# A change to a kernel

A Trainium2 kernel in raw Bass. Each change is traced through the code before it is run; then its result is given, and at the end why.

## The inputs

From the reference program:

~~~python
kernel_name = 'mk_adj_resnorm_d4_adj_r2_6f4469'
~~~

The reference program's inputs, by name, type and shape:

~~~text
x: float32 [8, 1024, 128]
adj: int32 [8, 1024, 1024]
L0_gnn_W: float32 [256, 128]
L0_gnn_b: float32 [128]
L1_gnn_W: float32 [128, 128]
L1_gnn_b: float32 [128]
L1_gnn_a: float32 [256]
L2_gnn_W: float32 [128, 128]
L2_gnn_a: float32 [256, 1]
L3_gnn_att_W: float32 [128, 128]
L3_gnn_W0: float32 [128, 128]
L3_gnn_b0: float32 [128]
L3_gnn_W1: float32 [128, 128]
L3_gnn_b1: float32 [128]
~~~

## The kernel

This version passes the check below. Parts that the changes do not touch are left out, as marked.

~~~python
import concourse.bass as bass
from concourse import mybir
from contextlib import ExitStack
F32 = mybir.dt.float32
BF16 = mybir.dt.bfloat16
F32R = mybir.dt.float32r
I32 = mybir.dt.int32
U32 = mybir.dt.uint32
ALU = mybir.AluOpType
ACT = mybir.ActivationFunctionType
AX = mybir.AxisListType
P = 128
SAMPLES = 25
NEG_SLOPE = 0.2
EPS = 1e-5
GROUP = 4
PARTS = 3
HALF = 4
RING = 3
LOWEST = -3.0e38
MASKED = 1000.0
GATHERED = 20
GATHERED_FIRST = 13
PICKED = SAMPLES - GATHERED
PICKED_FIRST = SAMPLES - GATHERED_FIRST
X_PARTS = 2
CHUNKS = 2
RSQRT_GUESS = float(0x5f3759df)
class Signal:
    def __init__(self, ctx, nc, name, per, unit=1, ahead=0, first=None):
        self.sem = ctx.enter_context(nc.semaphore(name))
        self.per, self.unit, self.ahead = per, unit, ahead
        self.extra = 0 if first is None else first - per
    def at(self, b, k):
        extra = 0 if isinstance(b, int) and b == 0 else self.extra
        return b * (self.per * self.unit) + (k + self.ahead + extra) * self.unit
    def raised_by(self, instruction):
        return instruction.then_inc(self.sem, self.unit)
class Steps:
    def __init__(self, eng):
        self.settle = eng.drain
    def done(self, instruction):
        pass
    def link(self, instruction):
        self.settle()
FIRST_TILES = 12
FIRST_POOL = {3: 0, 7: 1, 11: 2, 15: 3, 19: 4, 23: 5}
FIRST_LISTS = 16
FIRST_FEEDS = {13: 0, 17: 1}
ATTENTION_PICKS = {2: 4, 4: 5, 6: 6}
FEED_PLACE = {0: 0, 1: 1, 2: 2, 3: 7}
FEED = {0: (1, 2), 1: (1, 3), 2: (2, 0), 3: (2, 1)}
SIDE = {"layer 0": [("keys", 1, 1)],
        "gat 1": [("members", 1, 1)],
        "gat 1 heads": [("keys", 1, 2), ("pool", 1, 0)],
        "gat 2": [("members", 1, 2)],
        "gat 2 heads": [("keys", 1, 3), ("pool", 1, 1)],
        "attention": [("members", 1, 3), ("pool", 1, 2)],
        "steps": [("pool", 1, 3), ("keys", 2, 0), ("members", 2, 0), ("pool", 1, 4)],
        "last step": [("pool", 1, 5)],
        "end": [("pool", 1, 6), ("pool", 1, 7)]}
def gathered_slots(b):
    return GATHERED_FIRST if isinstance(b, int) and b == 0 else GATHERED
def picked_slots(b):
    return SAMPLES - gathered_slots(b)
def tops(b):
    return -(-gathered_slots(b) // 8) * 8
def ring_tiles(i, tiles):
    return len(range(i, tiles, RING))
def exists(b, ahead, graphs, in_loop):
    return in_loop or b + ahead < graphs
def build_graph_layers(nc, x, adj, w0, b0, w1, b1, a1, w2, a2, watt, w3a, b3a, w3b, b3b, out):
    B, N, C = x.shape
    T = N // P
    PAIRS = T // 2
    G = N // GROUP
    GP = P // GROUP
    LOOPED = B - 2
    TOP = tops(1)
    assert C == P and T == 2 * HALF and LOOPED % 2 == 0
    x_rows = x.rearrange("b n c -> (b n) c")
    x_tiles = x.rearrange("b (t p) c -> b p t c", p=P)
    out_tiles = out.rearrange("b (t p) c -> b p t c", p=P)
    adj_tiles = adj.rearrange("b (t p) m -> b t p m", p=P)
    with ExitStack() as ctx:
        def sb(name, shape, dt=F32):
            return ctx.enter_context(nc.sbuf_tensor(name, shape, dt))
        def ps(name, shape, dt=F32):
            return ctx.enter_context(nc.psum_tensor(name, shape, dt))
        def signal(name, per, unit=1, ahead=0, first=None):
            return Signal(ctx, nc, name, per, unit, ahead, first)
        ident = sb("ident", [P, P])
        ident_bf = sb("ident_bf", [P, P], BF16)
# ... lines 94 to 116 left out
        degree = [sb(f"degree{i}", [P, T]) for i in range(2)]
        isolated = [sb(f"isolated{i}", [P, T]) for i in range(2)]
        connected = [sb(f"connected{i}", [P, T]) for i in range(2)]
        pool_floor = [sb(f"pool_floor{i}", [P, T]) for i in range(2)]
        keys = sb("keys", [P, 2, G])
        top_keys = sb("top_keys", [P, 2, TOP])
        top_int = sb("top_int", [P, 2, TOP], I32)
        top_base = sb("top_base", [P, 2, TOP], I32)
        top_bit = sb("top_bit", [P, GROUP, 2, TOP], I32)
        members = sb("members", [P, 2, GROUP, TOP])
        top_members = sb("top_members", [P, 2, TOP])
        missing = sb("missing", [P, 2, GATHERED])
        row_base = sb("row_base", [P, 1])
        row_f = sb("row_f", [P, 2, GATHERED])
        rows = sb("rows", [P, T, GATHERED], U32)
        gathered = sb("gathered", [P, RING, GATHERED * C])
        running = [sb(f"running{h}", [P, T, N // 2], BF16) for h in range(2)]
        hot = [sb(f"hot{c}", [P, T // CHUNKS, N // 2], F32R) for c in range(CHUNKS)]
        x_parts = [sb(f"x_part{i}", [P, T, C], F32R) for i in range(X_PARTS)]
        best_t = sb("best_t", [P, N])
        pooled = sb("pooled", [P, T, C])
        xs = [sb(f"xs{i}", [P, T, C]) for i in range(2)]
        xt = sb("xt", [P, N])
        row_gain = sb("row_gain", [P, N])
        queries = row_gain
        work = sb("work", [P, 3, N])
# ... lines 143 to 177 left out
        offset = sb("offset", [P, T])
        spare = ps("spare", [P, 512])
        turn = spare[:, :].bitcast(BF16).rearrange("p (j n) -> p j n", j=T)
        packed = ps("packed", [P, 2, G])
        big = ps("big", [P, 4 * 512])
# ... lines 183 to 190 left out
        count_psum = signal("count_psum", 2 * T)
        count_taken = signal("count_taken", 2 * T)
        hot_ready = signal("hot_ready", 2 * PICKED * CHUNKS, first=2 * PICKED_FIRST * CHUNKS)
        hot_used = signal("hot_used", 2 * PICKED * CHUNKS, first=2 * PICKED_FIRST * CHUNKS)
        pick_maxed = signal("pick_maxed", 2 * PICKED, first=2 * PICKED_FIRST)
        weights = ctx.enter_context(nc.semaphore("weights"))
        consts = ctx.enter_context(nc.semaphore("consts"))
        counting = ctx.enter_context(nc.semaphore("counting"))
        reps_ready = ctx.enter_context(nc.semaphore("reps_ready"))
        setup_psum = ctx.enter_context(nc.semaphore("setup_psum"))
        setup_done = ctx.enter_context(nc.semaphore("setup_done"))
# ... lines 202 to 213 left out
        gathers_begun = ctx.enter_context(nc.semaphore("gathers_begun"))
        loads_begun = ctx.enter_context(nc.semaphore("loads_begun"))
# ... lines 216 to 254 left out
        N_CONST = 9 + GROUP
# ... lines 256 to 264 left out
        WEIGHTS_IN = 16 * len(loads)
        @block.sync
        def _(sp):
            def load_adj(b, t, freed=None, count=None):
                source = adj_tiles[b, t]
                if freed is not None:
                    sp.wait_ge(freed.sem, count)
                    sp.sem_inc(loads_begun, 1)
                adj_loaded[t % 2].raised_by(sp.dma_start(adj_in[:, t % 2, :], source))
            def load_next(b, t):
                load_adj(b, t, adj_converted, adj_converted.at(b, t - 1))
            def load_x(b, slot):
                if not (isinstance(b, int) and b < 2):
                    sp.wait_ge(out_stored.sem, out_stored.at(b - 1, 0))
                sp.dma_start(xs[slot][:, :, :], x_tiles[b]).then_inc(x_loaded[slot].sem, 16)
# ... lines 280 to 319 left out
        def _(pool):
            nc.gpsimd.memset(ident[:, :], 0.0).then_inc(consts, 1)
            nc.gpsimd.memset(pack_w[:, :], 0.0).then_inc(consts, 1)
            nc.gpsimd.memset(minus_one[:, :], -1.0).then_inc(consts, 1)
            nc.gpsimd.iota(group_key_i, pattern=[[-(1 << GROUP), G]], base=G << GROUP,
                           channel_multiplier=0).then_inc(consts, 1)
            pool.wait_ge(consts, 4)
            nc.gpsimd.affine_select(out=ident[:, :], in_=ident[:, :], compare_op=ALU.not_equal, fill=1.0,
                                    base=0, pattern=[[-1, P]], channel_multiplier=1).then_inc(consts, 1)
            for bit in range(GROUP):
                nc.gpsimd.affine_select(out=pack_w[:, :], in_=pack_w[:, :], compare_op=ALU.not_equal,
                                        fill=float(1 << bit), base=bit, pattern=[[GROUP, GP]],
                                        channel_multiplier=-1).then_inc(consts, 1)
                pool.wait_ge(consts, 6 + bit)
# ... lines 334 to 346 left out
            def gather(b, t):
                if t % 2 == 0:
                    pool.wait_ge(rows_ready.sem, rows_ready.at(b, t // 2 + 1))
                if t >= RING:
                    pool.wait_ge(rows_pooled.sem, rows_pooled.at(b, t - RING + 1))
                elif not (isinstance(b, int) and b == 0):
                    before = max(range(t, T, RING))
                    pool.wait_ge(rows_pooled.sem, rows_pooled.at(b, before + 1 - T))
# ... lines 355 to 365 left out
        def _(act):
            def convert(b, slot, pair, graph, place):
                for t in (2 * pair, 2 * pair + 1):
                    act.wait_ge(adj_loaded[t % 2].sem, adj_loaded[t % 2].at(graph, place + 1))
                    adj_converted.raised_by(nc.scalar.activation(
                        adj_bf[:, t % 2, :], adj_in[:, t % 2, :], ACT.Copy,
                        accum_out=degree[slot][:, t:t + 1]))
            def narrow(b, t, place):
                act.wait_ge(adj_loaded[t % 2].sem, adj_loaded[t % 2].at(b, place + t // 2 + 1))
                if t >= 2:
                    act.wait_ge(logits_psum.sem, logits_psum.at(b, t - 1))
                adj_narrowed.raised_by(nc.scalar.activation(
                    adj_less_1[:, t % 2, :], adj_in[:, t % 2, :], ACT.Identity, bias=minus_one[:, 0:1]))
            def take_turned(b, slot, t):
                act.wait_ge(adj_turned.sem, adj_turned.at(b, t + 1))
                adj_t_ready.raised_by(nc.scalar.copy(adj_t[slot][:, :, t * P:(t + 1) * P], turn[:, :, :]))
            def take_count(b, h, j):
                act.wait_ge(count_psum.sem, count_psum.at(b, T * h + j + 1))
                if j == 0 and not (isinstance(b, int) and b == 0):
                    act.wait_ge(hot_ready.sem, hot_ready.at(b, (h - 1) * PICKED * CHUNKS))
                count_taken.raised_by(nc.scalar.copy(running[h][:, j, :], spare[:, :]))
            def feed(b, slot, layer, part, in_loop):
                ahead, pair = FEED[layer]
                if exists(b, ahead, B, in_loop):
                    if part == 0:
                        convert(b + ahead, (slot + ahead) % 2, pair, b, FEED_PLACE[layer])
                    else:
                        for t in (2 * pair, 2 * pair + 1):
                            take_turned(b + ahead, (slot + ahead) % 2, t)
            def take_xt(b, layer):
                if layer == 0 and not (isinstance(b, int) and b == 0):
                    act.wait_ge(x_normed.sem, x_normed.at(b, 0))
                for h in range(2):
                    act.wait_ge(x_turned.sem, x_turned.at(b, 2 * layer + h + 1))
                    xt_ready.raised_by(nc.scalar.activation(xt[:, halves[h]], low[:, halves[h]], ACT.Copy,
                                                            accum_out=x_sum[:, h:h + 1]))
            def norm_half(b, slot, layer):
                act.wait_ge(norm_scale.sem, norm_scale.at(b, layer + 1))
                for t in range(T // 2, T):
                    if layer == 3 and t == T - 1:
                        act.wait_ge(x_normed.sem, x_normed.at(b, 4))
                    last = nc.scalar.activation(xs[slot][:, t, :], xs[slot][:, t, :], ACT.Identity,
                                                scale=rstd[:, t:t + 1], bias=offset[:, t:t + 1])
                x_normed2.raised_by(last)
            def take_xw(b, step, src):
                for h in range(2):
                    tiles = slice(HALF * h, HALF * h + HALF)
                    act.wait_ge(xw_psum.sem, xw_psum.at(b, 2 * step + h + 1))
                    xw_ready.raised_by(nc.scalar.copy(values[:, tiles, 0:C], src[:, tiles, :]))
            def gat(b, slot, layer, in_loop):
                l = layer - 1
# ... lines 417 to 425 left out
                act.wait_ge(sum_psum.sem, sum_psum.at(b, layer))
                sum_ready.raised_by(nc.scalar.copy(value_sum[:, 0:C], side[0:1, 512:512 + C]))
                act.wait_ge(value_gain_ready.sem, value_gain_ready.at(b, layer))
                for t in range(T):
                    if t % HALF == 0:
                        act.wait_ge(z_psum.sem, z_psum.at(b, 2 * l + t // HALF + 1))
                    last = nc.scalar.activation(values[:, t, 0:C], high_t[:, t, :], ACT.Copy,
                                                scale=values[:, t, C:C + 1])
                z_ready.raised_by(last)
                feed(b, slot, layer, 0, in_loop)
                if layer == 2 and exists(b, 1, B, in_loop):
                    for j in range(T):
                        take_count(b + 1, 1, j)
# ... lines 439 to 493 left out
            def first_feed(b, pair):
                convert(b, b, pair, 0, b * T // 2 + pair - FIRST_TILES // 2)
                for t in (2 * pair, 2 * pair + 1):
                    take_turned(b, b, t)
            act.wait_ge(consts, N_CONST)
            att_tanh.raised_by(nc.scalar.copy(ident_bf[:, :], ident[:, :]))
            nc.scalar.mul(ident_masked[:, :], ident[:, :], MASKED)
            nc.scalar.copy(group_key[:, :], group_key_i).then_inc(setup_done, 1)
            for pair in range(3):
                first_feed(0, pair)
# ... lines 504 to 530 left out
        def _(pe):
            def turn_adj(b, slot, t):
                pe.wait_ge(adj_converted.sem, adj_converted.at(b, t + 1))
                if not (isinstance(b, int) and b == 0 and t == 0):
                    pe.wait_ge(adj_t_ready.sem, adj_t_ready.at(b, t))
                for j in range(T):
                    last = nc.tensor.transpose(turn[:, j, :], adj_bf[:, t % 2, j * P:(j + 1) * P], ident_bf[:, :])
                adj_turned.raised_by(last)
            def pack(b, slot, pair):
                if not (isinstance(b, int) and b == 0 and pair == 0):
                    pe.wait_ge(packed_read.sem, packed_read.at(b, pair))
                for t in (2 * pair, 2 * pair + 1):
                    pe.wait_ge(adj_t_ready.sem, adj_t_ready.at(b, t + 1))
                    for j in range(T):
                        last = nc.tensor.matmul(packed[:, t % 2, j * GP:(j + 1) * GP],
                                                adj_t[slot][:, j, t * P:(t + 1) * P], pack_w[:, :],
                                                start=True, stop=True)
                packed_ready.raised_by(last)
            def spare_counted(b, h):
                pe.wait_ge(count_taken.sem, count_taken.at(b, T * h + T))
            def spare_maxed(b, q):
                pe.wait_ge(pick_maxed.sem, pick_maxed.at(b, q + 1))
            def spare_turned(b, t):
                pe.wait_ge(adj_t_ready.sem, adj_t_ready.at(b, t + 1))
            def count(b, slot, h, j):
                if j:
                    pe.wait_ge(count_taken.sem, count_taken.at(b, T * h + j))
                    nc.tensor.matmul(spare[:, :], count_rest[:, :], adj_t[slot][:, j - 1, halves[h]], start=False,
                                     stop=False, skip_group_check=True)
                count_psum.raised_by(nc.tensor.matmul(spare[:, :], count_through[:, :], adj_t[slot][:, j, halves[h]],
                                                      start=(j == 0), stop=(j == T - 1), skip_group_check=True))
            def pick(b, q):
                if q == 0:
                    pe.wait_ge(x_split.sem, x_split.at(b, 1))
                per = T // CHUNKS
                for c in range(CHUNKS):
                    pe.wait_ge(hot_ready.sem, hot_ready.at(b, CHUNKS * q + c + 1))
                    for j in range(per):
                        m = per * c + j
                        for part in range(X_PARTS):
                            last = nc.tensor.matmul(spare[:, :], x_parts[part][:, m, :], hot[c][:, j, :],
                                                    start=(m == 0 and part == 0),
                                                    stop=(m == T - 1 and part == X_PARTS - 1))
                    hot_used.raised_by(last)
            def feed_pair(b, slot, pair):
                turn_adj(b, slot, 2 * pair)
                turn_adj(b, slot, 2 * pair + 1)
                pack(b, slot, pair)
            def feed(b, slot, layer, in_loop):
                ahead, pair = FEED[layer]
                if exists(b, ahead, B, in_loop):
                    feed_pair(b + ahead, (slot + ahead) % 2, pair)
            def add_bias(dst, i):
                for h in range(2):
                    nc.tensor.matmul(dst[:, HALF * h:HALF * h + HALF, :], ones_bf[:, :],
                                     bias_parts[:, i, :, :].to_broadcast([PARTS, HALF, P]),
                                     start=True, stop=False, skip_group_check=True)
            def project(dst, w, tiles, biased):
                for t in tiles:
                    last = nc.tensor.matmul(dst[:, t, :], xt[:, t * P:(t + 1) * P], w, start=not biased,
                                            stop=True, skip_group_check=True)
                return last
            def turn_x(b, slot, layer):
                for h in range(2):
                    if layer:
                        half_normed = (x_normed, x_normed2)[h]
                        pe.wait_ge(half_normed.sem, half_normed.at(b, layer))
                    for t in range(HALF * h, HALF * h + HALF):
                        last = nc.tensor.transpose(low[:, t * P:(t + 1) * P], xs[slot][:, t, :], ident[:, :])
                    x_turned.raised_by(last)
            def gat(b, slot, layer, in_loop):
# ... lines 602 to 616 left out
                for h in range(2):
                    last = nc.tensor.matmul(side[0:1, 512:512 + C], x_sum[:, h:h + 1], w, start=(h == 0),
                                            stop=(l == 1 and h == 1))
                if l == 0:
                    last = nc.tensor.matmul(side[0:1, 512:512 + C], n_nodes[:, :], b1_row[:, :], start=False,
# ... lines 622 to 624 left out
                if l == 0:
                    add_bias(high_t, 1)
                z_psum.raised_by(project(high_t, w, range(HALF), l == 0))
                z_psum.raised_by(project(high_t, w, range(HALF, T), l == 0))
                if exists(b, 1, B, in_loop):
                    if layer == 1:
                        spare_turned(b + 1, 5)
                        pick(b + 1, 0)
                    else:
                        spare_maxed(b + 1, 1)
                        pick(b + 1, 2)
                        spare_maxed(b + 1, 2)
                pe.wait_ge(row_gain_ready.sem, row_gain_ready.at(b, layer))
                pe.wait_ge(sum_ready.sem, sum_ready.at(b, layer))
                for t in range(T):
                    if t == HALF:
                        pe.wait_ge(z_ready.sem, z_ready.at(b, layer))
                    nc.tensor.matmul(heads[:, t, 0:C + 1], iso_row[:, t * P:(t + 1) * P], value_sum[:, :],
                                     start=(t % 2 == 0), stop=False, skip_group_check=True)
                for j in range(T):
                    pe.wait_ge(gat_probs.sem, gat_probs.at(b, l * T + j + 1))
                    for t in range(T):
                        last = nc.tensor.matmul(heads[:, t, 0:C + 1], probs_t[:, j, t * P:(t + 1) * P],
                                                values[:, j, :], start=False, stop=(j == T - 1),
                                                skip_group_check=True)
                        if j == T - 1 and t % 2 == 1:
                            gat_heads.raised_by(last)
                    if layer == 2 and exists(b, 1, B, in_loop):
                        count(b + 1, 1 - slot, 1, j)
                if layer == 1:
                    if exists(b, 1, B, in_loop):
                        spare_maxed(b + 1, 0)
                        feed(b, slot, layer, in_loop)
                        spare_turned(b + 1, T - 1)
                        pick(b + 1, 1)
                elif exists(b, 1, B, in_loop):
                    spare_counted(b + 1, 1)
                    feed(b, slot, layer, in_loop)
                    if exists(b, 2, B, in_loop):
                        spare_turned(b + 2, 1)
                    pick(b + 1, 3)
            def graph(b, slot, in_loop):
                pe.wait_ge(x_loaded[slot].sem, x_loaded[slot].at(b, 2 - slot))
                if not (isinstance(b, int) and b == 0):
                    pe.wait_ge(att_tanh.sem, att_tanh.at(b, 0))
                turn_x(b, slot, 0)
# ... lines 671 to 678 left out
                for h in range(2):
# ... lines 680 to 688 left out
                    sage_psum.raised_by(last)
                if exists(b, 1, B, in_loop):
                    spare_counted(b + 1, 0)
                    feed(b, slot, 0, in_loop)
                pe.wait_ge(iso_ready.sem, iso_ready.at(b, 1))
# ... lines 694 to 702 left out
                for h in range(2):
                    xw_psum.raised_by(project(low_t, w3_sb[0][:, :], range(HALF * h, HALF * h + HALF), True))
                pe.wait_ge(q_ready.sem, q_ready.at(b, 1))
                pe.wait_ge(xw_ready.sem, xw_ready.at(b, 2))
                def first_step(h, tiles):
                    for m in tiles:
                        last = nc.tensor.matmul(low[:, halves[h]], values[:, m, 0:C], probs_t[:, m, halves[h]],
                                                start=(m == 0), stop=(m == T - 1))
                    return last
                for t in range(T + 2):
# ... lines 713 to 727 left out
                        first_step(0, range(2 * (t - T), 2 * (t - T) + 2))
                    if t >= 2:
                        pe.wait_ge(diag_ready.sem, diag_ready.at(b, t - 1))
                        if t >= 3:
                            pe.wait_ge(att_t_ready.sem, att_t_ready.at(b, t - 2))
                        for m in range(T):
                            last = nc.tensor.matmul(side_t[:, m, :], work[:, (t - 2) % 3, m * P:(m + 1) * P],
                                                    recip_diag[:, t % 2, :], start=True, stop=True)
                        att_turned.raised_by(last)
                    if t in ATTENTION_PICKS and exists(b, 1, B, in_loop):
                        spare_maxed(b + 1, ATTENTION_PICKS[t] - 1)
                        pick(b + 1, ATTENTION_PICKS[t])
                att_heads.raised_by(first_step(0, range(4, T)))
                pe.wait_ge(att_t_ready.sem, att_t_ready.at(b, T))
                att_heads.raised_by(first_step(1, range(T)))
                if exists(b, 1, B, in_loop):
                    spare_maxed(b + 1, 6)
                    pick(b + 1, 7)
                add_bias(high_t, 3)
                for h in range(2):
                    pe.wait_ge(att_tanh.sem, att_tanh.at(b, h + 1))
                    xw_psum.raised_by(project(high_t, w3_sb[1][:, :], range(HALF * h, HALF * h + HALF), True))
                if exists(b, 1, B, in_loop):
                    spare_maxed(b + 1, 7)
                    pick(b + 1, 8)
                pe.wait_ge(xw_ready.sem, xw_ready.at(b, 4))
                for t in range(T):
                    for m in range(T):
                        last = nc.tensor.matmul(low_t[:, t, :], probs_t[:, m, t * P:(t + 1) * P], values[:, m, 0:C],
                                                start=(m == 0), stop=(m == T - 1))
                    if t % HALF == HALF - 1:
                        att_heads.raised_by(last)
                if exists(b, 1, B, in_loop):
                    spare_maxed(b + 1, 8)
                    feed(b, slot, 3, in_loop)
                    if exists(b, 2, B, in_loop):
                        spare_turned(b + 2, 3)
                    pick(b + 1, 9)
                    if exists(b, 2, B, in_loop):
                        spare_maxed(b + 1, 9)
                        for j in range(T):
                            count(b + 2, slot, 0, j)
            pe.wait_ge(consts, N_CONST)
            pe.wait_ge(setup_done, 1)
            for pair in range(3):
                feed_pair(0, 0, pair)
            pe.wait_ge(weights, WEIGHTS_IN)
            pe.wait_ge(reps_ready, 1)
            for l in range(2):
# ... lines 777 to 786 left out
                                            gat_arep[l][:, h, :], start=True, stop=True)
            last.then_inc(setup_psum, 1)
            pe.wait_ge(setup_done, 3)
            spare_turned(0, 5)
            for j in range(T):
                count(0, 0, 0, j)
            spare_counted(0, 0)
            feed_pair(0, 0, 3)
            spare_turned(0, T - 1)
            for j in range(T):
                count(0, 0, 1, j)
            spare_counted(0, 1)
            for q in range(2 * PICKED_FIRST):
                if q:
                    spare_maxed(0, q - 1)
                pick(0, q)
                if q in FIRST_FEEDS:
                    spare_maxed(0, q)
                    feed_pair(1, 1, FIRST_FEEDS[q])
                    spare_turned(1, 2 * FIRST_FEEDS[q] + 1)
            spare_maxed(0, 2 * PICKED_FIRST - 1)
            for j in range(T):
                count(1, 1, 0, j)
            with pe.Fori(0, LOOPED // 2) as two:
                graph(two * 2, 0, True)
# ... lines 812 to 815 left out
        def _(dve):
            steps = Steps(dve)
            done, settle, link = steps.done, steps.settle, steps.link
            def bc(ap, shape):
                return ap.to_broadcast(shape)
            def top_lists(dst, src, count):
                for k in range(0, count, 8):
                    if k:
                        for i in range(2):
                            done(nc.vector.match_replace(out=src[i], in_to_replace=dst[:, i, k - 8:k],
                                                         in_values=src[i], imm_value=0.0))
                        settle()
                    for i in range(2):
                        done(nc.vector.max(dst[:, i, k:k + 8], src[i]))
                    settle()
            def find_keys(b, slot, pair):
# ... lines 832 to 837 left out
                for i in range(2):
                    done(nc.vector.scalar_tensor_tensor(out=keys[:, i, :], in0=packed[:, i, :], scalar=0.0,
                                                        in1=group_key[:, :], op0=ALU.is_gt, op1=ALU.mult))
                settle()
                packed_read.raised_by(nc.vector.tensor_tensor(keys[:, :, :], keys[:, :, :], packed[:, :, :], ALU.add))
                settle()
                top_lists(top_keys, [keys[:, i, :] for i in range(2)], tops(b))
            def find_members(b, slot, pair):
                two = slice(2 * pair, 2 * pair + 2)
                k, n = tops(b), gathered_slots(b)
                link(nc.vector.tensor_copy(top_int[:, :, 0:k], top_keys[:, :, 0:k]))
                done(nc.vector.tensor_scalar(top_base[:, :, 0:k], top_int[:, :, 0:k], GROUP, 2,
                                             ALU.logical_shift_right, ALU.logical_shift_left))
                for bit in range(GROUP):
                    done(nc.vector.tensor_scalar(top_bit[:, bit, :, 0:k], top_int[:, :, 0:k], bit, 1,
                                                 ALU.logical_shift_right, ALU.bitwise_and))
                settle()
                for bit in range(GROUP):
                    done(nc.vector.scalar_tensor_tensor(out=members[:, :, bit, 0:k], in0=top_base[:, :, 0:k],
                                                        scalar=float(bit), in1=top_bit[:, bit, :, 0:k],
                                                        op0=ALU.subtract, op1=ALU.mult))
                settle()
                top_lists(top_members, [members[:, i, :, 0:k] for i in range(2)], k)
                first = top_members[:, :, 0:n]
                link(nc.vector.scalar_tensor_tensor(out=missing[:, :, 0:n], in0=first, scalar=0.0,
# ... lines 863 to 871 left out
            def pool_tile(b, slot, t):
                ring = rows_gathered[t % RING]
                n = gathered_slots(b)
                dve.wait_ge(ring.sem, ring.at(b, (t // RING + 1) * n))
                if t == 0 and not (isinstance(b, int) and b == 0):
                    dve.wait_ge(pooled_turned.sem, pooled_turned.at(b, 0))
                link(nc.vector.tensor_reduce(
                    pooled[:, t, :], gathered[:, t % RING, 0:n * C].rearrange("p (k c) -> p c k", k=n), AX.X, ALU.max))
                rows_pooled.raised_by(nc.vector.tensor_scalar(
                    pooled[:, t, :], pooled[:, t, :], connected[slot][:, t:t + 1], pool_floor[slot][:, t:t + 1],
                    ALU.mult, ALU.max))
            def side_work(b, slot, place, in_loop):
                stages = {"keys": find_keys, "members": find_members, "pool": pool_tile}
                for stage, ahead, i in SIDE[place]:
                    if exists(b, ahead, B, in_loop):
                        stages[stage](b + ahead, (slot + ahead) % 2, i)
            def split_x(b, slot):
                dve.wait_ge(x_loaded[slot].sem, x_loaded[slot].at(b, 2 - slot))
                if not (isinstance(b, int) and b == 0):
                    dve.wait_ge(hot_used.sem, hot_used.at(b, 0))
                link(nc.vector.tensor_copy(x_parts[0][:, :, :], xs[slot][:, :, :]))
                x_split.raised_by(nc.vector.tensor_tensor(x_parts[1][:, :, :], xs[slot][:, :, :],
                                                          x_parts[0][:, :, :].bitcast(F32), ALU.subtract))
            def make_hot(b, q):
                h, s = divmod(q, picked_slots(b))
                per = T // CHUNKS
                for c in range(CHUNKS):
                    dve.wait_ge(count_taken.sem, count_taken.at(b, T * h + per * (c + 1)))
                    if q or not (isinstance(b, int) and b == 0):
                        dve.wait_ge(hot_used.sem, hot_used.at(b, CHUNKS * (q - 1) + c + 1))
                    hot_ready.raised_by(nc.vector.tensor_scalar(
                        hot[c][:, :, :], running[h][:, per * c:per * (c + 1), :],
                        float(2 * (gathered_slots(b) + s) + 1), None, ALU.is_equal))
            def max_pick(b, q):
                h, s = divmod(q, picked_slots(b))
                settle()
                dve.wait_ge(hot_used.sem, hot_used.at(b, CHUNKS * (q + 1)))
                if s == 0:
                    pick_maxed.raised_by(nc.vector.tensor_copy(best_t[:, halves[h]], spare[:, :]))
                else:
                    pick_maxed.raised_by(nc.vector.tensor_tensor(best_t[:, halves[h]], best_t[:, halves[h]],
                                                                 spare[:, :], ALU.max))
            def half_stats(slot, h):
                for t in range(HALF * h, HALF * h + HALF):
                    done(nc.vector.bn_stats(stats[:, t, :], xs[slot][:, t, :]))
            def layer_norm(slot):
                settle()
                for t in range(T):
                    done(nc.vector.bn_aggr(moments[:, t, :], stats[:, t, :]))
                settle()
                link(nc.vector.tensor_scalar(spread[:, :], moments[:, :, 1], EPS, None, ALU.add))
                link(nc.vector.tensor_scalar(guess[:, :], spread[:, :].bitcast(I32), 1, None,
                                             ALU.logical_shift_right))
                link(nc.vector.tensor_scalar(rstd[:, :].bitcast(I32), guess[:, :], -1.0, RSQRT_GUESS,
                                             ALU.mult, ALU.add))
                for _ in range(3):
                    link(nc.vector.tensor_tensor(error[:, :], rstd[:, :], rstd[:, :], ALU.mult))
                    link(nc.vector.scalar_tensor_tensor(out=error[:, :], in0=error[:, :], scalar=-0.5,
                                                        in1=spread[:, :], op0=ALU.mult, op1=ALU.mult))
                    link(nc.vector.scalar_tensor_tensor(out=rstd[:, :], in0=error[:, :], scalar=1.5,
                                                        in1=rstd[:, :], op0=ALU.add, op1=ALU.mult))
                norm_scale.raised_by(nc.vector.scalar_tensor_tensor(
                    out=offset[:, :], in0=moments[:, :, 0], scalar=-1.0, in1=rstd[:, :],
                    op0=ALU.mult, op1=ALU.mult))
                for t in range(T // 2):
                    last = nc.vector.tensor_scalar(xs[slot][:, t, :], xs[slot][:, t, :], moments[:, t, 0:1],
                                                   rstd[:, t:t + 1], ALU.subtract, ALU.mult)
                x_normed.raised_by(last)
            def gat(b, slot, layer, in_loop):
                picks = exists(b, 1, B, in_loop)
                if picks and layer == 1:
                    split_x(b + 1, 1 - slot)
                    make_hot(b + 1, 0)
                elif picks:
                    max_pick(b + 1, 1)
                    make_hot(b + 1, 2)
                side_work(b, slot, f"gat {layer}", in_loop)
                l = layer - 1
# ... lines 950 to 963 left out
                shifts_ready.raised_by(nc.vector.tensor_scalar(col_shift[:, :], crest[:, :], NEG_SLOPE - 1.0, None,
                                                               ALU.mult))
                dve.wait_ge(row_gain_ready.sem, row_gain_ready.at(b, layer))
                for j in range(T):
                    gat_probs.raised_by(nc.vector.scalar_tensor_tensor(
                        out=probs_t[:, j, :], in0=row_gain[:, :], scalar=col_gain[:, j:j + 1],
                        in1=adj_t[slot][:, j, :], op0=ALU.max, op1=ALU.mult))
                if picks:
                    max_pick(b + 1, 2 * layer - 2)
                    make_hot(b + 1, 2 * layer - 1)
                side_work(b, slot, f"gat {layer} heads", in_loop)
                for t in range(0, T, 2):
                    dve.wait_ge(gat_heads.sem, gat_heads.at(b, (l * T + t) // 2 + 1))
                    gat_recip.raised_by(nc.vector.reciprocal(recip[:, t:t + 2], heads[:, t:t + 2, C]))
                for h in range(2):
                    tiles = slice(4 * h, 4 * h + 4)
                    dve.wait_ge(elu_ready.sem, elu_ready.at(b, 2 * l + h + 1))
                    link(nc.vector.scalar_tensor_tensor(out=xs[slot][:, tiles, :], in0=relu_part[:, tiles, :],
                                                        scalar=-1.0, in1=xs[slot][:, tiles, :],
                                                        op0=ALU.add, op1=ALU.add))
                    link(nc.vector.scalar_tensor_tensor(out=xs[slot][:, tiles, :], in0=exp_part[:, tiles, :],
                                                        scalar=1.0, in1=xs[slot][:, tiles, :],
                                                        op0=ALU.min, op1=ALU.add))
                    half_stats(slot, h)
                layer_norm(slot)
            def graph(b, slot, in_loop):
# ... lines 990 to 1002 left out
                gat(b, slot, 2, in_loop)
                picks = exists(b, 1, B, in_loop)
                if picks:
                    max_pick(b + 1, 3)
                    make_hot(b + 1, 4)
                side_work(b, slot, "attention", in_loop)
                for t in range(T + 1):
                    if t < T:
                        dve.wait_ge(logits_psum.sem, logits_psum.at(b, t + 1))
                        row_max.raised_by(nc.vector.tensor_reduce(neg_max[:, t:t + 1], (low, high)[t % 2], AX.X,
                                                                  ALU.max, negate=True))
                    if t >= 1:
                        dve.wait_ge(att_exp.sem, att_exp.at(b, t))
                        link(nc.vector.reciprocal(recip[:, t - 1:t], row_sum[:, t - 1:t]))
                        if t >= 3:
                            dve.wait_ge(att_turned.sem, att_turned.at(b, t - 2))
                        diag_ready.raised_by(nc.vector.tensor_scalar(
                            recip_diag[:, (t + 1) % 2, :], ident[:, :], recip[:, t - 1:t], None, ALU.mult))
                    if picks and t - 1 in ATTENTION_PICKS:
                        max_pick(b + 1, ATTENTION_PICKS[t - 1])
                        make_hot(b + 1, ATTENTION_PICKS[t - 1] + 1)
                side_work(b, slot, "steps", in_loop)
                if picks:
                    max_pick(b + 1, 7)
                    make_hot(b + 1, 8)
                side_work(b, slot, "last step", in_loop)
                if picks:
                    max_pick(b + 1, 8)
                    make_hot(b + 1, 9)
                for h in range(2):
                    dve.wait_ge(att_tanh.sem, att_tanh.at(b, 2 + h + 1))
                    link(nc.vector.tensor_tensor(
                        flat[:, halves[h]], flat[:, halves[h]],
                        head[:, HALF * h:HALF * h + HALF, :].rearrange("p t c -> p (t c)"), ALU.add))
                    half_stats(slot, h)
                layer_norm(slot)
                if picks:
                    max_pick(b + 1, 9)
                side_work(b, slot, "end", in_loop)
            x_normed.raised_by(nc.vector.memset(row_base[:, :], 0.0))
            dve.wait_ge(consts, N_CONST)
            settle()
            dve.wait_ge(setup_done, 1)
            for pair in range(2):
                find_keys(0, 0, pair)
                find_members(0, 0, pair)
            dve.wait_ge(weights, WEIGHTS_IN)
# ... lines 1050 to 1064 left out
                        in1=bias_parts[:, :, :, :], op0=ALU.mult, op1=ALU.add)
                settle()
            for stage in (find_keys, find_members):
                stage(0, 0, 2)
            split_x(0, 0)
            make_hot(0, 0)
            for stage in (find_keys, find_members):
                stage(0, 0, 3)
            for q in range(1, 2 * PICKED_FIRST + 1):
                if q < 2 * PICKED_FIRST:
                    make_hot(0, q)
                max_pick(0, q - 1)
                if q in FIRST_POOL:
                    pool_tile(0, 0, FIRST_POOL[q])
                if q == FIRST_LISTS:
                    find_keys(1, 1, 0)
                elif q == FIRST_LISTS + 1:
                    find_members(1, 1, 0)
            for t in range(len(FIRST_POOL), T):
                pool_tile(0, 0, t)
            dve.wait_ge(setup_done, 3)
            with dve.Fori(0, LOOPED // 2) as two:
# ... lines 1087 to 1090 left out
_INS = ['x', 'adj', 'L0_gnn_W', 'L0_gnn_b', 'L1_gnn_W', 'L1_gnn_b', 'L1_gnn_a', 'L2_gnn_W', 'L2_gnn_a',
        'L3_gnn_att_W', 'L3_gnn_W0', 'L3_gnn_b0', 'L3_gnn_W1', 'L3_gnn_b1']
def kernel(**inputs):
# ... lines 1094 to 1099 left out
    for name in _INS:
        a = _np.ascontiguousarray(inputs[name])
        arrays[f"in_{name}_dram"] = a
        args.append(nc.dram_tensor(f"in_{name}_dram", a.shape, _mybir.dt.from_np(a.dtype), kind="ExternalInput").ap())
    out = nc.dram_tensor("out_0_dram", inputs["x"].shape, _mybir.dt.float32, kind="ExternalOutput").ap()
# ... lines 1105 to 1108 left out
~~~

## The check

Each version is built for the chip and then run in the instruction-level simulator with its race detector on. The run must end, and the outputs must be finite and agree with the reference within bounds. A version can fail by a data race, a semaphore race, a deadlock, NaN or inf, wrong values, a read of memory that it has not written, or a refusal by the build. The simulator fills memory that was never written with NaN and refuses most reads of bytes that still belong to an earlier tile.

## Change 1, to the kernel above

~~~diff
--- before.py
+++ after.py
@@ -19,7 +19,7 @@
 RING = 3
 LOWEST = -3.0e38
 MASKED = 1000.0
-GATHERED = 20
+GATHERED = 22
 GATHERED_FIRST = 13
 PICKED = SAMPLES - GATHERED
 PICKED_FIRST = SAMPLES - GATHERED_FIRST
@@ -47,7 +47,6 @@
 FIRST_POOL = {3: 0, 7: 1, 11: 2, 15: 3, 19: 4, 23: 5}
 FIRST_LISTS = 16
 FIRST_FEEDS = {13: 0, 17: 1}
-ATTENTION_PICKS = {2: 4, 4: 5, 6: 6}
 FEED_PLACE = {0: 0, 1: 1, 2: 2, 3: 7}
 FEED = {0: (1, 2), 1: (1, 3), 2: (2, 0), 3: (2, 1)}
 SIDE = {"layer 0": [("keys", 1, 1)],
@@ -123,14 +122,14 @@
         top_int = sb("top_int", [P, 2, TOP], I32)
         top_base = sb("top_base", [P, 2, TOP], I32)
         top_bit = sb("top_bit", [P, GROUP, 2, TOP], I32)
-        members = sb("members", [P, 2, GROUP, TOP])
+        members = keys[:, :, 0:GROUP * TOP].rearrange("p i (g k) -> p i g k", g=GROUP)
         top_members = sb("top_members", [P, 2, TOP])
         missing = sb("missing", [P, 2, GATHERED])
         row_base = sb("row_base", [P, 1])
         row_f = sb("row_f", [P, 2, GATHERED])
         rows = sb("rows", [P, T, GATHERED], U32)
         gathered = sb("gathered", [P, RING, GATHERED * C])
-        running = [sb(f"running{h}", [P, T, N // 2], BF16) for h in range(2)]
+        running = sb("running", [P, T, N // 2], BF16)
         hot = [sb(f"hot{c}", [P, T // CHUNKS, N // 2], F32R) for c in range(CHUNKS)]
         x_parts = [sb(f"x_part{i}", [P, T, C], F32R) for i in range(X_PARTS)]
         best_t = sb("best_t", [P, N])
@@ -381,9 +380,9 @@
                 adj_t_ready.raised_by(nc.scalar.copy(adj_t[slot][:, :, t * P:(t + 1) * P], turn[:, :, :]))
             def take_count(b, h, j):
                 act.wait_ge(count_psum.sem, count_psum.at(b, T * h + j + 1))
-                if j == 0 and not (isinstance(b, int) and b == 0):
-                    act.wait_ge(hot_ready.sem, hot_ready.at(b, (h - 1) * PICKED * CHUNKS))
-                count_taken.raised_by(nc.scalar.copy(running[h][:, j, :], spare[:, :]))
+                if j == 0 and not (isinstance(b, int) and b == 0 and h == 0):
+                    act.wait_ge(hot_ready.sem, hot_ready.at(b, h * picked_slots(b) * CHUNKS))
+                count_taken.raised_by(nc.scalar.copy(running[:, j, :], spare[:, :]))
             def feed(b, slot, layer, part, in_loop):
                 ahead, pair = FEED[layer]
                 if exists(b, ahead, B, in_loop):
@@ -633,7 +632,6 @@
                     else:
                         spare_maxed(b + 1, 1)
                         pick(b + 1, 2)
-                        spare_maxed(b + 1, 2)
                 pe.wait_ge(row_gain_ready.sem, row_gain_ready.at(b, layer))
                 pe.wait_ge(sum_ready.sem, sum_ready.at(b, layer))
                 for t in range(T):
@@ -649,8 +647,11 @@
                                                 skip_group_check=True)
                         if j == T - 1 and t % 2 == 1:
                             gat_heads.raised_by(last)
-                    if layer == 2 and exists(b, 1, B, in_loop):
-                        count(b + 1, 1 - slot, 1, j)
+                    if layer == 2 and j >= HALF and exists(b, 1, B, in_loop):
+                        if j == HALF:
+                            spare_maxed(b + 1, 2)
+                        for k in range(2 * (j - HALF), 2 * (j - HALF) + 2):
+                            count(b + 1, 1 - slot, 1, k)
                 if layer == 1:
                     if exists(b, 1, B, in_loop):
                         spare_maxed(b + 1, 0)
@@ -734,22 +735,16 @@
                             last = nc.tensor.matmul(side_t[:, m, :], work[:, (t - 2) % 3, m * P:(m + 1) * P],
                                                     recip_diag[:, t % 2, :], start=True, stop=True)
                         att_turned.raised_by(last)
-                    if t in ATTENTION_PICKS and exists(b, 1, B, in_loop):
-                        spare_maxed(b + 1, ATTENTION_PICKS[t] - 1)
-                        pick(b + 1, ATTENTION_PICKS[t])
                 att_heads.raised_by(first_step(0, range(4, T)))
                 pe.wait_ge(att_t_ready.sem, att_t_ready.at(b, T))
                 att_heads.raised_by(first_step(1, range(T)))
                 if exists(b, 1, B, in_loop):
-                    spare_maxed(b + 1, 6)
-                    pick(b + 1, 7)
+                    spare_maxed(b + 1, 3)
+                    pick(b + 1, 4)
                 add_bias(high_t, 3)
                 for h in range(2):
                     pe.wait_ge(att_tanh.sem, att_tanh.at(b, h + 1))
                     xw_psum.raised_by(project(high_t, w3_sb[1][:, :], range(HALF * h, HALF * h + HALF), True))
-                if exists(b, 1, B, in_loop):
-                    spare_maxed(b + 1, 7)
-                    pick(b + 1, 8)
                 pe.wait_ge(xw_ready.sem, xw_ready.at(b, 4))
                 for t in range(T):
                     for m in range(T):
@@ -758,13 +753,13 @@
                     if t % HALF == HALF - 1:
                         att_heads.raised_by(last)
                 if exists(b, 1, B, in_loop):
-                    spare_maxed(b + 1, 8)
+                    spare_maxed(b + 1, 4)
                     feed(b, slot, 3, in_loop)
                     if exists(b, 2, B, in_loop):
                         spare_turned(b + 2, 3)
-                    pick(b + 1, 9)
+                    pick(b + 1, 5)
                     if exists(b, 2, B, in_loop):
-                        spare_maxed(b + 1, 9)
+                        spare_maxed(b + 1, 5)
                         for j in range(T):
                             count(b + 2, slot, 0, j)
             pe.wait_ge(consts, N_CONST)
@@ -793,12 +788,13 @@
             spare_counted(0, 0)
             feed_pair(0, 0, 3)
             spare_turned(0, T - 1)
-            for j in range(T):
-                count(0, 0, 1, j)
-            spare_counted(0, 1)
             for q in range(2 * PICKED_FIRST):
                 if q:
                     spare_maxed(0, q - 1)
+                if q == PICKED_FIRST:
+                    for j in range(T):
+                        count(0, 0, 1, j)
+                    spare_counted(0, 1)
                 pick(0, q)
                 if q in FIRST_FEEDS:
                     spare_maxed(0, q)
@@ -900,7 +896,7 @@
                     if q or not (isinstance(b, int) and b == 0):
                         dve.wait_ge(hot_used.sem, hot_used.at(b, CHUNKS * (q - 1) + c + 1))
                     hot_ready.raised_by(nc.vector.tensor_scalar(
-                        hot[c][:, :, :], running[h][:, per * c:per * (c + 1), :],
+                        hot[c][:, :, :], running[:, per * c:per * (c + 1), :],
                         float(2 * (gathered_slots(b) + s) + 1), None, ALU.is_equal))
             def max_pick(b, q):
                 h, s = divmod(q, picked_slots(b))
@@ -970,11 +966,14 @@
                         in1=adj_t[slot][:, j, :], op0=ALU.max, op1=ALU.mult))
                 if picks:
                     max_pick(b + 1, 2 * layer - 2)
-                    make_hot(b + 1, 2 * layer - 1)
+                if picks and layer == 1:
+                    make_hot(b + 1, 1)
                 side_work(b, slot, f"gat {layer} heads", in_loop)
                 for t in range(0, T, 2):
                     dve.wait_ge(gat_heads.sem, gat_heads.at(b, (l * T + t) // 2 + 1))
                     gat_recip.raised_by(nc.vector.reciprocal(recip[:, t:t + 2], heads[:, t:t + 2, C]))
+                if picks and layer == 2:
+                    make_hot(b + 1, 3)
                 for h in range(2):
                     tiles = slice(4 * h, 4 * h + 4)
                     dve.wait_ge(elu_ready.sem, elu_ready.at(b, 2 * l + h + 1))
@@ -1018,17 +1017,11 @@
                             dve.wait_ge(att_turned.sem, att_turned.at(b, t - 2))
                         diag_ready.raised_by(nc.vector.tensor_scalar(
                             recip_diag[:, (t + 1) % 2, :], ident[:, :], recip[:, t - 1:t], None, ALU.mult))
-                    if picks and t - 1 in ATTENTION_PICKS:
-                        max_pick(b + 1, ATTENTION_PICKS[t - 1])
-                        make_hot(b + 1, ATTENTION_PICKS[t - 1] + 1)
                 side_work(b, slot, "steps", in_loop)
                 if picks:
-                    max_pick(b + 1, 7)
-                    make_hot(b + 1, 8)
+                    max_pick(b + 1, 4)
+                    make_hot(b + 1, 5)
                 side_work(b, slot, "last step", in_loop)
-                if picks:
-                    max_pick(b + 1, 8)
-                    make_hot(b + 1, 9)
                 for h in range(2):
                     dve.wait_ge(att_tanh.sem, att_tanh.at(b, 2 + h + 1))
                     link(nc.vector.tensor_tensor(
@@ -1037,7 +1030,7 @@
                     half_stats(slot, h)
                 layer_norm(slot)
                 if picks:
-                    max_pick(b + 1, 9)
+                    max_pick(b + 1, 5)
                 side_work(b, slot, "end", in_loop)
             x_normed.raised_by(nc.vector.memset(row_base[:, :], 0.0))
             dve.wait_ge(consts, N_CONST)
@@ -1071,9 +1064,11 @@
             for stage in (find_keys, find_members):
                 stage(0, 0, 3)
             for q in range(1, 2 * PICKED_FIRST + 1):
-                if q < 2 * PICKED_FIRST:
+                if q % PICKED_FIRST:
                     make_hot(0, q)
                 max_pick(0, q - 1)
+                if q == PICKED_FIRST:
+                    make_hot(0, q)
                 if q in FIRST_POOL:
                     pool_tile(0, 0, FIRST_POOL[q])
                 if q == FIRST_LISTS:
~~~

### Trace

**Step 1. Hunks.**
- `GATHERED` 20→22: `PICKED` is 3, so a later graph has 6 picks. It resizes `gathered`, `missing`, `row_f`, `rows` and the `per` of `hot_ready`, `hot_used`, `pick_maxed`.
- `ATTENTION_PICKS` removed.
- `members` becomes a view of `keys`. `running` becomes one buffer.
- `take_count`: new wait on `hot_ready`, new destination.
- PE, layer 2: `spare_maxed(b + 1, 2)` moves to `j == HALF`, and the counts run two per j for j=4..7.
- PE attention: picks 4, 5, 6 at t=2, 4, 6 removed; pick 4 now follows `first_step(1, ...)`, pick 5 comes at the end.
- PE start: the second count moves into the q loop at q=12.
- DVE: `make_hot` reads the single `running`; hots and maxes are renumbered; the start loop is special at q=12.

**Step 2. Sizes.** The assertions and slices give T=8, HALF=4, C=128, hence N=1024 and G=256. `tops(1)` was 24 for 20 slots and is 24 for 22, so TOP does not move. `gathered` grows by 3·2·128·4 = 3072 bytes. One `running` frees 8·512·2 = 8192, and `members` frees 768. `missing`, `row_f` and `rows` grow by 96 bytes together. The SBUF total falls.

**Step 3. Is the `members` view legal and safe?** 4·24 = 96 ≤ 256, so the slice fits. Free-dim strides 256, 24, 1 keep partitions in dim 0. Could `members` overwrite live keys? `find_members` reads `top_keys`, and `top_lists` in `find_keys` ends in `settle()`, so `keys` is dead by then. Could the next `find_keys` overwrite live members? `SIDE` gives keys 1, members 1, keys 2, members 2, keys 3, members 3, then keys and members of the next graph's pair 0. Startup alternates too. Each `find_members` reaches the `settle()` ending its own `top_lists` before another `find_keys`. For graph 0, k=16 uses stride 24, and exactly those columns are written before they are read. The later lines of `find_members` are left out, but the view's printed lifetime closes.

**Step 4. Semaphore arithmetic.** `hot_ready.per` = 2·3·2 = 12, first = 2·12·2 = 48, extra 36. At graph 1, k=0: 12+0+36 = 48, all of graph 0's hots. At graph 2, k=0: 60 = 48+12. `pick_maxed`: per 6, first 24; graph 1 starts at 24. `make_hot(1, 0)` waits for `hot_used` 47 and 48, both reachable. Thresholds are 45, 47, 49 for slots 22, 23, 24; 22+3 = 25 samples. These small odd integers are exact in BF16.

**Step 5. Is `running` overwritten while DVE still reads it?** The new wait is `hot_ready.at(b, h * picked_slots(b) * CHUNKS)`.
- Graph 0, h=0: no wait, first use.
- Graph 0, h=1: 1·12·2 = 24, which is hots 0..11.
- Graph 1, h=0: 48. Graph 1, h=1: 48+6 = 54, hots 0, 1, 2.
- Symbolic b takes `picked_slots` 3, the same formula.

`hot_ready` is attached to the `tensor_scalar` that reads `running`, so it fires on completion. Only j=0 waits, and the later copies follow on ACT, a strict FIFO queue by the Trainium skill's PSUM page. Readers wait for `count_taken` at T·h+4(c+1), so the new half is present. The write-after-read suspicion closes.

**Step 6. Startup by hand.** PE counts half 0, turns pair 3, then q=0..11 pick. DVE at q=11: `make_hot(0, 11)`, `max_pick(0, 10)`. At q=12, `q % PICKED_FIRST` is 0, so `max_pick(0, 11)` comes first. PE at q=12 waits `spare_maxed(0, 11)`, then counts half 1. ACT waits `hot_ready` 24, already met. DVE `make_hot(0, 12)` waits `count_taken` 12 and 16. PE passes `spare_counted(0, 1)` and picks 12. No cycle. Trip 13 makes hot 13 after `hot_used` of pick 12. Trip 24 makes no hot and maxes pick 23. Total 24 hots and 24 maxes, as wanted.

Can ACT, now held longer at its second count, starve something needed sooner? `pool_tile` at q=3, 7, 11 needs gathers 0..2. For these gathers of graph 0, the printed part of `gather` asks only for `rows_ready`. Lines 504–530, 280–319 and the remainder of `gather`, where `loads_begun` may be used, are left out; a cycle through that pacing cannot be confirmed or excluded.

**Step 7. Gat layers in the loop.** Layer 1: picks 0 and 1, hots 0 and 1, `max_pick` 0. Layer 2: DVE `max_pick(1)`, `make_hot(2)`; PE `spare_maxed(1)`, pick 2. DVE issues all eight `gat_probs`, then `max_pick(2)`. PE runs j=0..3 without touching `spare`; at j=4 it waits for max 2, which needs nothing from later PE work. Counts are then 0,1 / 2,3 / 4,5 / 6,7, all eight once. Each count with k>0 waits for `count_taken`, and k=0 follows `spare_maxed`. ACT needs `hot_ready` for hots 0..2, of which hot 2 is made at the start of layer 2. `gat_heads` at j=7 is raised before counts 6 and 7. DVE then waits for `count_taken` in `make_hot(3)` before asking for `elu_ready`; ACT's counts are printed in `gat` independently of that. No cycle in the printed lines.

Is accumulation in `spare` disturbed by interleaved heads? `spare` is a 2 KiB bank of its own, and by the Trainium skill's PSUM page `first_mm` clears only its own bank × quadrants. It holds.

**Step 8. Did moving `spare_maxed(2)` remove a needed order?** It formerly made the heads start after DVE's probabilities. Each j still waits on `gat_probs`, t=4 waits on `z_ready`, and ACT/PE ordering is through `row_gain_ready` and `sum_ready`. The final graph takes this path with no pick wait at all, as `exists` is false there. The adj_t overwrite by the layer 2 feed follows PE's wait for all eight `gat_probs`, and `take_turned` waits for PE. Closed.

**Step 9. Attention and end.** DVE: max 3, hot 4; after "steps", max 4, hot 5; after `layer_norm`, max 5. PE: pick 3 after layer 2's feed, `spare_maxed(3)` and pick 4, `spare_maxed(4)`, feed 3, pick 5, `spare_maxed(5)`, count of b+2. Every use of `spare` follows its last reader. `att_heads` increments that lead to `att_tanh` precede `spare_maxed(4)`, so DVE is not held in a ring. With b=B-2 the count and feed are skipped but pick 5 still follows max 4. `divmod(3, 3)` gives h=1, s=0: half 1 starts with a copy, correctly.

Removed DVE blocks carried `settle()`: the neighbours use `link`, which drains, or start with a semaphore wait. `diag_ready` writes alternate buffers and waits `att_turned`. Added `make_hot(3)` writes only `hot`, after `hot_used` of pick 2. Fine.

**Step 10. Consumers of `best_t`.** Lines 671–688 and 990–1002 are left out, so their wait counts are unseen. First overwriting by `max_pick(b + 1, 0)` stays in layer 1.

**Step 11. Weighing.** No printed fault was found. The riskiest access is ACT's overwrite of the single `running` for half 1, closed by the `hot_ready` wait at `h * picked_slots(b) * CHUNKS`. The residual risk is startup pacing through unseen loads and gathers, which would show as a deadlock. The forecast is a pass.

Verdict before the run: it passes the check (chance of passing: 83 in 100).

### Result

The version passed the check.

## Why change 1 passed

A near version deadlocked:

~~~text
DeadlockException: Deadlock detected!
simulate(): machine quiescent with 35 timeline(s) still parked — deadlock:
  core 0 I-1513: parked on SemWait { wait: SyncWait { sync_type: semaphore, id: 101, ant_name: Some("count_psum"), wait_mode: sem_ge_imm, wait_value: Some(9), wait_reg: None }, receive_overhead_ns: 4 }
  core 0 I-3166: parked on SemWait { wait: SyncWait { sync_type: semaphore, id: 105, ant_name: Some("pick_maxed"), wait_mode: sem_ge_imm, wait_value: Some(12), wait_reg: None }, receive_overhead_ns: 29 }
~~~

From that version to this one:

~~~diff
--- before.py
+++ after.py
@@ -1065,7 +1065,9 @@
                 stage(0, 0, 3)
             for q in range(1, 2 * PICKED_FIRST + 1):
-                if q < 2 * PICKED_FIRST:
+                if q % PICKED_FIRST:
                     make_hot(0, q)
                 max_pick(0, q - 1)
+                if q == PICKED_FIRST:
+                    make_hot(0, q)
                 if q in FIRST_POOL:
                     pool_tile(0, 0, FIRST_POOL[q])
~~~

The easiest place to break is the switch to half 1 of graph 0. With one `running`, half 1 may be copied in only after hots 0 to 11 have read half 0, and the count reuses `spare`, so PE at q=12 runs `spare_maxed(0, 11)` before `count(0, 0, 1, j)`. DVE must therefore issue `max_pick(0, 11)` before anything that needs half 1. `if q % PICKED_FIRST:` skips the early hot at q=12, and `if q == PICKED_FIRST:` makes it after `max_pick(0, q - 1)`.

The near version called `make_hot(0, 12)` first. That waits for `count_taken` 8+4 = 12, which ACT raises only after `count_psum` 9 and later. PE raises `count_psum` 9 only after `pick_maxed` 12, and DVE raises that in the `max_pick(0, 11)` queued behind its own wait. The message shows waits for exactly 9 and 12. They are likely ACT's `take_count(0, 1, 0)` and PE's `spare_maxed(0, 11)`; the printed message does not name the engines.

The kernel before the change had the early hot too, but counted half 1 before any pick, into its own `running[1]`. The deciding rule comes from the code: a wait must not precede, on its queue, the increment it depends on. In the passing version ACT's `hot_ready` wait of 24 also guards the overwrite.

On a chip. No chip run of this version is shown, and a pass in the simulator leaves that open.

The trace in hindsight. The forecast was right. Step 6 decided it: it ran q=12 by hand, with `max_pick(0, 11)` first, PE's count next, and `make_hot(0, 12)` waiting for `count_taken` 12 and 16. It found 24 hots and 24 maxes, and both recount correctly. Step 5's thresholds 24, 48 and 54 also hold. The startup pacing doubt in step 6 rested on left-out lines and is settled for the simulator by the pass, as are the unseen consumers of `best_t` in step 10. Step 3 left part of `find_members` unseen; the run had no fault there either.

To carry over. When two buffers are merged into one and the refill moves into a pick loop, walk the trip at the switch on each queue. Check that the consumer issues the signal the refill waits for before it waits for the refilled data.
